# A change to a kernel

A Trainium2 kernel in Tile for eight cores. Each change is traced through the code before it is run; then its result is given, and at the end why.

## The inputs

From the reference program:

~~~python
kernel_name = 'mk_prb_d1_jaxref_r8_58ccf2'
~~~

The reference program's inputs, by name, type and shape, before any split over the cores:

~~~text
L0_attn_x: bfloat16 [2, 1024, 256]
L0_attn_W_q: bfloat16 [256, 256]
L0_attn_W_k: bfloat16 [256, 64]
L0_attn_W_v: bfloat16 [256, 64]
L0_attn_W_o: bfloat16 [256, 256]
L0_ffn_Wr: bfloat16 [256, 8]
L0_ffn_Wg: bfloat16 [8, 256, 256]
L0_ffn_Wu: bfloat16 [8, 256, 256]
L0_ffn_Wd: bfloat16 [8, 256, 256]
~~~

## The kernel

This version passes the check below.

~~~python
import math
import ml_dtypes
import numpy as np
import concourse.bass as bass
from concourse import mybir
BF = mybir.dt.bfloat16
F32 = mybir.dt.float32
ACT = mybir.ActivationFunctionType
ALU = mybir.AluOpType
AX = mybir.AxisListType
S = 1024
D = 256
NH = 16
NKV = 4
HD = 16
NE = 8
LIMIT = 7.0
EPS = 1e-5
def input_shard_spec():
    return {"L0_attn_x": ("core_a", None, None)}
def rope_tables():
    pos = np.arange(S, dtype=np.float64)
    half = HD // 2
    freq = 1.0 / 10000.0 ** (np.arange(half) / half)
    ang = pos[None, :] * freq[:, None]
    c = np.repeat(np.cos(ang), 2, axis=0)
    s = np.repeat(np.sin(ang), 2, axis=0)
    csk = np.tile(np.concatenate([c, s], 0), (4, 1))
    cos = np.tile(c, (8, 1))
    sin = np.tile(s, (8, 1))
    csk2 = np.concatenate([csk, csk], 1).astype(ml_dtypes.bfloat16)
    cs = np.stack([cos, sin], 1).astype(ml_dtypes.bfloat16)
    return csk2, cs
def kernel(tc, ins, outs):
    nc = tc.nc
    x_d = ins["L0_attn_x"]
    out_d = outs[0]
    csk_np, cs_np = rope_tables()
    csk_d = nc.inline_tensor(csk_np, name="rope_k")
    cs_d = nc.inline_tensor(cs_np, name="rope_q")
    id_d = nc.inline_tensor(np.eye(128).astype(ml_dtypes.bfloat16), name="ident128")
    from contextlib import ExitStack
    with ExitStack() as st:
        const = st.enter_context(tc.sbuf_pool(name="const", bufs=1))
        work = st.enter_context(tc.sbuf_pool(name="work", bufs=2))
        epool = st.enter_context(tc.sbuf_pool(name="epool", bufs=4))
        ps = st.enter_context(tc.psum_pool(name="ps", bufs=1))
        def sc_tile(dt=F32, shape=None):
            return ps.tile(shape or [128, 2, 512], dt, tag="sc", bufs=3, name="sc")
        def ff_tile(shape, dt=F32):
            return ps.tile(shape, dt, tag="ff", bufs=1, name="ff")
        pid = nc.sync.partition_id()
        x_sb = const.tile([128, 8, D], BF, name="x_sb")
        offs = [nc.sync.snap(((pid + b) % 4) * 256) for b in range(4)]
        for b in range(4):
            nc.sync.dma_start(
                out=x_sb[:, 2 * b:2 * b + 2, :],
                in_=x_d[0, bass.ds(offs[b], 256), :].rearrange("(t p) d -> p t d", p=128))
        csk = const.tile([128, S], BF, name="csk")
        cs = const.tile([128, 2, 256], BF, name="cs")
        nc.sync.dma_start(out=cs[:], in_=cs_d[:, :, bass.ds(offs[0], 256)])
        nc.sync.dma_start(out=csk[:], in_=csk_d[:, bass.ds(offs[0], S)])
        wq = const.tile([128, 2, D], BF, name="wq")
        wk = const.tile([128, 2, 64], BF, name="wk")
        wv = const.tile([128, 2, 64], BF, name="wv")
        wr = const.tile([128, 2, NE], BF, name="wr")
        wo = const.tile([128, 2, D], BF, name="wo")
        ident = const.tile([128, 128], BF, name="ident")
        kp = "(k p) n -> p k n"
        nc.scalar.dma_start(out=wq[:], in_=ins["L0_attn_W_q"].rearrange(kp, p=128))
        nc.scalar.dma_start(out=wk[:], in_=ins["L0_attn_W_k"].rearrange(kp, p=128))
        nc.scalar.dma_start(out=ident[:], in_=id_d[:, :])
        nc.scalar.dma_start(out=wv[:], in_=ins["L0_attn_W_v"].rearrange(kp, p=128))
        nc.scalar.dma_start(out=wr[:], in_=ins["L0_ffn_Wr"].rearrange(kp, p=128))
        wg = const.tile([128, NE, 2, D], BF, name="wg")
        wu = const.tile([128, NE, 2, D], BF, name="wu")
        wd = const.tile([128, NE, 2, D], BF, name="wd")
        for e0 in range(0, NE, 2):
            for w, nm in ((wg, "L0_ffn_Wg"), (wu, "L0_ffn_Wu")):
                nc.sync.dma_start(out=w[:, e0:e0 + 2], in_=ins[nm][e0:e0 + 2].rearrange("e (k p) n -> p e k n", p=128))
        nc.sync.dma_start(out=wd[:], in_=ins["L0_ffn_Wd"].rearrange("e (k p) n -> p e k n", p=128))
        nc.sync.dma_start(out=wo[:], in_=ins["L0_attn_W_o"].rearrange(kp, p=128))
        eps_t = const.tile([128, 1], F32, name="eps_t")
        nc.vector.memset(eps_t[:], EPS)
        ones = const.tile([128, 128], BF, name="ones")
        nc.vector.memset(ones[:], 1.0)
        vaug = const.tile([128, 8, NKV, HD + 1], BF, name="vaug")
        nc.vector.memset(vaug[:], 1.0)
        wqa = const.tile([128, 2, NH, 2, HD], BF, name="wqa")
        wqb = const.tile([128, 2, NH, 2, HD], BF, name="wqb")
        wq_h = wq[:].rearrange("p k (h d) -> p (k h) d", d=HD)
        wqa_v = wqa[:].rearrange("p k h u d -> p (k h) u d")
        wqb_v = wqb[:].rearrange("p k h u (i two) -> p (k h) u i two", two=2)
        wq_p = wq[:].rearrange("p k (h i two) -> p (k h) i two", two=2, i=8)
        for u in range(2):
            nc.gpsimd.tensor_copy(out=wqa_v[:, :, u, :], in_=wq_h)
            nc.gpsimd.tensor_scalar(out=wqb_v[:, :, u, :, 0], in0=wq_p[:, :, :, 1], scalar1=-1.0, scalar2=0.0, op0=ALU.mult, op1=ALU.add)
            nc.gpsimd.tensor_copy(out=wqb_v[:, :, u, :, 1], in_=wq_p[:, :, :, 0])
        wkx = const.tile([128, 2, NKV, 2, HD], BF, name="wkx")
        wk_h = wk[:].rearrange("p k (h d) -> p (k h) d", d=HD)
        wkx_v = wkx[:].rearrange("p k h u d -> p (k h) u d")
        wkx_p = wkx[:].rearrange("p k h u (i two) -> p (k h) u i two", two=2)
        wk_p = wk[:].rearrange("p k (h i two) -> p (k h) i two", two=2, i=8)
        nc.vector.tensor_copy(out=wkx_v[:, :, 0, :], in_=wk_h)
        nc.vector.tensor_scalar(out=wkx_p[:, :, 1, :, 0], in0=wk_p[:, :, :, 1], scalar1=-1.0, scalar2=None, op0=ALU.mult)
        nc.vector.tensor_copy(out=wkx_p[:, :, 1, :, 1], in_=wk_p[:, :, :, 0])
        stats = const.tile([128, 8, 6], F32, name="stats")
        mv = const.tile([128, 8, 2], F32, name="mv")
        rstd = const.tile([128, 8], F32, name="rstd")
        nmr = const.tile([128, 8], F32, name="nmr")
        xn = const.tile([128, 8, D], BF, name="xn")
        xnT = const.tile([128, 2, S], BF, name="xnT")
        xT = const.tile([128, 2, 256], BF, name="xT")
        def ln_block(b):
            t0, t1 = 2 * b, 2 * b + 2
            for t in range(t0, t1):
                nc.vector.bn_stats(out=stats[:, t, :], in_=x_sb[:, t, :])
            for t in range(t0, t1):
                nc.vector.bn_aggr(out=mv[:, t, :], in_=stats[:, t, :])
            nc.scalar.activation(rstd[:, t0:t1], mv[:, t0:t1, 1], ACT.Sqrt, bias=eps_t[:], scale=1.0)
            nc.vector.reciprocal(rstd[:, t0:t1], rstd[:, t0:t1])
            nc.vector.scalar_tensor_tensor(nmr[:, t0:t1], mv[:, t0:t1, 0], -1.0, rstd[:, t0:t1], ALU.mult, ALU.mult)
            nc.vector.tensor_scalar(out=xn[:, t0, :], in0=x_sb[:, t0, :], scalar1=rstd[:, t0:t0 + 1], scalar2=nmr[:, t0:t0 + 1], op0=ALU.mult, op1=ALU.add)
            nc.scalar.activation(xn[:, t0 + 1, :], x_sb[:, t0 + 1, :], ACT.Identity, bias=nmr[:, t0 + 1:t0 + 2], scale=rstd[:, t0 + 1:t0 + 2])
        def transposes(dst, src, tiles):
            n = len(tiles)
            pt = sc_tile(BF, [128, 2, n, 128])
            for k in range(2):
                for j, t in enumerate(tiles):
                    nc.tensor.transpose(pt[:, k, j, :], src[:, t, k * 128:(k + 1) * 128], ident[:])
            nc.vector.tensor_copy(out=dst, in_=pt[:].rearrange("p k t c -> p k (t c)"))
        kk = const.tile([128, S], BF, name="kk")
        def kproj(c0, n):
            pk = sc_tile(F32, [128, n])
            for k in range(2):
                nc.tensor.matmul(pk[:], wkx[:, k].rearrange("p h u d -> p (h u d)"), xnT[:, k, c0:c0 + n], start=(k == 0), stop=(k == 1))
            nc.vector.tensor_tensor(kk[:, c0:c0 + n], pk[:], csk[:, c0:c0 + n], ALU.mult)
        def vproj(t0, n):
            pv = sc_tile(F32, [128, n, 64])
            for t in range(n):
                for k in range(2):
                    nc.tensor.matmul(pv[:, t, :], xnT[:, k, (t0 + t) * 128:(t0 + t + 1) * 128], wv[:, k, :], start=(k == 0), stop=(k == 1))
            nc.vector.tensor_copy(out=vaug[:, t0:t0 + n, :, 0:HD], in_=pv[:].rearrange("p t (g d) -> p t g d", d=HD))
        qq = const.tile([128, 4, 256], BF, name="qq")
        qa = const.tile([128, 4, 256], BF, name="qa")
        qb = const.tile([128, 4, 256], BF, name="qb")
        def qproj():
            for wsrc, dst, ci in ((wqa, qa, 0), (wqb, qb, 1)):
                pq = sc_tile(F32, [128, 4, 256])
                for rep in range(4):
                    for k in range(2):
                        nc.tensor.matmul(pq[:, rep, :], wsrc[:, k, rep * 4:rep * 4 + 4].rearrange("p h u d -> p (h u d)"), xnT[:, k, 0:256], start=(k == 0), stop=(k == 1))
                nc.vector.tensor_tensor(dst[:], pq[:], cs[:, ci, :].unsqueeze(1).to_broadcast([128, 4, 256]), ALU.mult)
            nc.vector.tensor_tensor(qq[:], qa[:], qb[:], ALU.add)
        ln_block(0)
        transposes(xnT[:, :, 0:256], xn, [0, 1])
        kproj(0, 256)
        qproj()
        for b in range(1, 4):
            ln_block(b)
        for b in range(1, 4):
            transposes(xnT[:, :, 256 * b:256 * b + 256], xn, [2 * b, 2 * b + 1])
            kproj(256 * b, 256)
        vproj(0, 8)
        transposes(xT[:], x_sb, [0, 1])
        prt = ff_tile([128, 3, NE])
        for t in range(2):
            for k in range(2):
                nc.tensor.matmul(prt[:, t, :], xT[:, k, t * 128:(t + 1) * 128], wr[:, k, :], start=(k == 0), stop=(k == 1))
        for k in range(2):
            nc.tensor.matmul(prt[:, 2, :], ones[:], wr[:, k, :], start=(k == 0), stop=(k == 1))
        rt = const.tile([128, 3, NE], F32, name="rt")
        nc.vector.tensor_copy(out=rt[:], in_=prt[:])
        lg = const.tile([128, 2, NE], F32, name="lg")
        mx = const.tile([128, 2, 8], F32, name="mx")
        negm = const.tile([128, 2], F32, name="negm")
        for t in range(2):
            nc.vector.tensor_scalar(out=negm[:, t:t + 1], in0=mv[:, t, 0:1], scalar1=-1.0, scalar2=None, op0=ALU.mult)
            nc.vector.scalar_tensor_tensor(lg[:, t, :], rt[:, 2, :], negm[:, t:t + 1], rt[:, t, :], ALU.mult, ALU.add)
            nc.vector.tensor_scalar(out=lg[:, t, :], in0=lg[:, t, :], scalar1=rstd[:, t:t + 1], scalar2=None, op0=ALU.mult)
            nc.vector.max(out=mx[:, t, :], in_=lg[:, t, :])
        ex = const.tile([128, 2, NE], F32, name="ex")
        msk = const.tile([128, 2, NE], F32, name="msk")
        nm1 = const.tile([128, 2], F32, name="nm1")
        den2 = const.tile([128, 2], F32, name="den2")
        wgt = const.tile([128, 2, NE], BF, name="wgt")
        nc.vector.tensor_scalar(out=nm1[:], in0=mx[:, :, 0], scalar1=-1.0, scalar2=None, op0=ALU.mult)
        for t in range(2):
            nc.scalar.activation(ex[:, t, :], lg[:, t, :], ACT.Exp, bias=nm1[:, t:t + 1], scale=1.0)
            nc.vector.scalar_tensor_tensor(msk[:, t, :], lg[:, t, :], mx[:, t, 1:2], ex[:, t, :], ALU.is_ge, ALU.mult)
        nc.vector.tensor_reduce(out=den2[:], in_=msk[:], axis=AX.X, op=ALU.add)
        nc.vector.reciprocal(den2[:], den2[:])
        nc.vector.tensor_tensor(wgt[:], msk[:], den2[:].unsqueeze(2).to_broadcast([128, 2, NE]), ALU.mult)
        wbc = const.tile([128, NE, 256], BF, name="wbc")
        for e0 in range(0, NE, 4):
            pw = sc_tile(F32, [128, 4, 256])
            for e in range(4):
                for t in range(2):
                    nc.tensor.matmul(pw[:, e, t * 128:(t + 1) * 128], wgt[:, t, e0 + e:e0 + e + 1].to_broadcast([128, 128]), ident[:], start=True, stop=True)
            nc.vector.tensor_scalar(out=wbc[:, e0:e0 + 4, :], in0=pw[:], scalar1=0.5, scalar2=None, op0=ALU.mult)
        act_t = const.tile([128, 2, NE, 2, 128], BF, name="act_t")
        fin = const.tile([128, 2, D], BF, name="fin")
        attn = const.tile([128, 2, NH, HD], BF, name="attn")
        def ffn_piece(h, e):
            gu = ff_tile([128, 2, 2, 128])
            for m, w in enumerate((wg, wu)):
                for c in range(2):
                    for k in range(2):
                        nc.tensor.matmul(gu[:, m, c, :], w[:, e, k, c * 128:(c + 1) * 128], xnT[:, k, h * 128:(h + 1) * 128], start=(k == 0), stop=(k == 1))
            g = work.tile([128, 2, 128], BF, tag="g", bufs=3, name="g")
            u = work.tile([128, 2, 128], BF, tag="u", bufs=3, name="u")
            nc.vector.tensor_copy(out=g[:], in_=gu[:, 0])
            nc.vector.tensor_tensor(u[:], gu[:, 1], wbc[:, e, h * 128:(h + 1) * 128].unsqueeze(1).to_broadcast([128, 2, 128]), ALU.mult)
            t = work.tile([128, 2, 128], F32, tag="t", bufs=3, name="t")
            nc.scalar.activation(t[:], g[:], ACT.Tanh, scale=0.5)
            a = work.tile([128, 2, 128], BF, tag="a", bufs=3, name="a")
            nc.vector.scalar_tensor_tensor(a[:], t[:], 1.0, g[:], ALU.add, ALU.mult)
            nc.vector.tensor_scalar(out=a[:], in0=a[:], scalar1=2 * LIMIT, scalar2=-2 * LIMIT, op0=ALU.min, op1=ALU.max)
            nc.gpsimd.tensor_tensor(act_t[:, h, e], a[:], u[:], ALU.mult)
        def down(h):
            o = ff_tile([128, D])
            for e in range(NE):
                for c in range(2):
                    nc.tensor.matmul(o[:], act_t[:, h, e, c, :], wd[:, e, c, :], start=(e == 0 and c == 0), stop=False)
            return o
        def scores(h, kt):
            bufs = [sc_tile(), sc_tile()]
            for g in range(4):
                p0 = 32 * g
                nc.tensor.matmul(bufs[g // 2][:, g % 2, :], kk[p0:p0 + 32, kt * 128:(kt + 1) * 128], qq[p0:p0 + 32, :, h * 128:(h + 1) * 128], start=True, stop=True)
            return bufs
        def expo(sc):
            e = epool.tile([128, 2, 4, 128], BF, tag="e", name="e")
            nc.scalar.activation(e[:].rearrange("p g r q -> p (g r q)"), sc[:].rearrange("p g q -> p (g q)"), ACT.Exp, scale=0.25)
            return e
        def av_step(av, e, kt, pair):
            for gi in range(2):
                g = 2 * pair + gi
                for rep in range(4):
                    hd = rep * 4 + g
                    nc.tensor.matmul(av[:, hd, :], e[:, gi, rep, :], vaug[:, kt, g, :], start=(kt == 0 and pair == 0 and gi == 0 and rep == 0), stop=(kt == 7), skip_group_check=True)
        def attn_norm(h, av):
            rec = work.tile([128, NH], F32, tag="rec", name="rec")
            nc.vector.reciprocal(rec[:], av[:, :, HD])
            nc.vector.tensor_tensor(attn[:, h], av[:, :, 0:HD], rec[:].unsqueeze(2).to_broadcast([128, NH, HD]), ALU.mult)
        def attn_out(h, o):
            pt = sc_tile(BF, [128, 2, 128])
            av_flat = attn[:, h].rearrange("p n d -> p (n d)")
            for k in range(2):
                nc.tensor.transpose(pt[:, k, :], av_flat[:, k * 128:(k + 1) * 128], ident[:])
            aT = work.tile([128, 2, 128], BF, tag="aT", name="aT")
            nc.vector.tensor_copy(out=aT[:], in_=pt[:])
            for k in range(2):
                nc.tensor.matmul(o[:], aT[:, k, :], wo[:, k, :], start=False, stop=(k == 1))
            nc.vector.tensor_tensor(fin[:, h, :], o[:], x_sb[:, h, :], ALU.add)
        for h in range(2):
            av = ps.tile([128, NH, HD + 1], F32, tag="av", bufs=1, name="av")
            nxt = scores(h, 0)
            for kt in range(8):
                cur = nxt
                es = [expo(cur[0]), expo(cur[1])]
                if kt < 7:
                    nxt = scores(h, kt + 1)
                for p in range(2):
                    av_step(av, es[p], kt, p)
                ffn_piece(h, kt)
            o = down(h)
            attn_norm(h, av)
            attn_out(h, o)
        every = const.tile([128, 8, 2, D], BF, name="every")
        with tc.collective(replica_groups=[list(range(8))], shared_outs=[every[:]], sems=1) as cc:
            (recv,) = cc.sems
            cc.remote_dma_broadcast_einops(every[:].rearrange("p r t d -> p r (t d)"), fin[:].rearrange("p t d -> p (t d)"), remote_sem=recv, repeat="R p f -> S p R f")
            cc.wait_inc(recv, 16, acquire=[every[:]])
        nc.sync.dma_start(out=out_d.rearrange("b (r t p) d -> p (b r) t d", p=128, t=2), in_=every[:])
~~~

## The check

Each version is built for the chip and then run in the instruction-level simulator with its race detector on. The run must end, and the outputs must be finite and agree with the reference within bounds. A version can fail by a data race, a semaphore race, a deadlock, NaN or inf, wrong values, a read of memory that it has not written, or a refusal by the build. The simulator fills memory that was never written with NaN and refuses most reads of bytes that still belong to an earlier tile. Tile gives a tile its slot at its first write; tiles of one tag take their slots in the order in which the code first writes them, while other ready work may be reordered; a deadlock over slots is found when the kernel is built.

## Change 1, to the kernel above

~~~diff
--- before.py
+++ after.py
@@ -42,24 +42,27 @@
     from contextlib import ExitStack
     with ExitStack() as st:
         const = st.enter_context(tc.sbuf_pool(name="const", bufs=1))
-        work = st.enter_context(tc.sbuf_pool(name="work", bufs=2))
-        epool = st.enter_context(tc.sbuf_pool(name="epool", bufs=4))
+        work = st.enter_context(tc.sbuf_pool(name="work", bufs=3))
+        epool = st.enter_context(tc.sbuf_pool(name="epool", bufs=8))
         ps = st.enter_context(tc.psum_pool(name="ps", bufs=1))
-        def sc_tile(dt=F32, shape=None):
-            return ps.tile(shape or [128, 2, 512], dt, tag="sc", bufs=3, name="sc")
-        def ff_tile(shape, dt=F32):
-            return ps.tile(shape, dt, tag="ff", bufs=1, name="ff")
+        count = [0]
+        def bank(b, shape, dt=F32):
+            count[0] += 1
+            return ps.tile(shape, dt, offset=2048 * b, name="ps%d" % count[0])
+        x_sb = const.tile([128, 8, D], BF, name="x_sb")
+        cs = const.tile([128, 2, 256], BF, name="cs")
+        csk = const.tile([128, S], BF, name="csk")
         pid = nc.sync.partition_id()
-        x_sb = const.tile([128, 8, D], BF, name="x_sb")
-        offs = [nc.sync.snap(((pid + b) % 4) * 256) for b in range(4)]
-        for b in range(4):
-            nc.sync.dma_start(
-                out=x_sb[:, 2 * b:2 * b + 2, :],
-                in_=x_d[0, bass.ds(offs[b], 256), :].rearrange("(t p) d -> p t d", p=128))
-        csk = const.tile([128, S], BF, name="csk")
-        cs = const.tile([128, 2, 256], BF, name="cs")
-        nc.sync.dma_start(out=cs[:], in_=cs_d[:, :, bass.ds(offs[0], 256)])
-        nc.sync.dma_start(out=csk[:], in_=csk_d[:, bass.ds(offs[0], S)])
+        off = nc.sync.snap((pid % 4) * 256)
+        def load_x(b, o):
+            nc.sync.dma_start(out=x_sb[:, 2 * b:2 * b + 2, :], in_=x_d[0, bass.ds(o, 256), :].rearrange("(t p) d -> p t d", p=128))
+        load_x(0, off)
+        offs = [off] + [nc.sync.snap(((pid + b) % 4) * 256) for b in range(1, 4)]
+        load_x(1, offs[1])
+        nc.sync.dma_start(out=cs[:], in_=cs_d[:, :, bass.ds(off, 256)])
+        nc.sync.dma_start(out=csk[:], in_=csk_d[:, bass.ds(off, S)])
+        load_x(2, offs[2])
+        load_x(3, offs[3])
         wq = const.tile([128, 2, D], BF, name="wq")
         wk = const.tile([128, 2, 64], BF, name="wk")
         wv = const.tile([128, 2, 64], BF, name="wv")
@@ -75,35 +78,17 @@
         wg = const.tile([128, NE, 2, D], BF, name="wg")
         wu = const.tile([128, NE, 2, D], BF, name="wu")
         wd = const.tile([128, NE, 2, D], BF, name="wd")
+        ek = "e (k p) n -> p e k n"
         for e0 in range(0, NE, 2):
-            for w, nm in ((wg, "L0_ffn_Wg"), (wu, "L0_ffn_Wu")):
-                nc.sync.dma_start(out=w[:, e0:e0 + 2], in_=ins[nm][e0:e0 + 2].rearrange("e (k p) n -> p e k n", p=128))
-        nc.sync.dma_start(out=wd[:], in_=ins["L0_ffn_Wd"].rearrange("e (k p) n -> p e k n", p=128))
+            for w, nm in ((wg, "L0_ffn_Wg"), (wu, "L0_ffn_Wu"), (wd, "L0_ffn_Wd")):
+                nc.sync.dma_start(out=w[:, e0:e0 + 2], in_=ins[nm][e0:e0 + 2].rearrange(ek, p=128))
         nc.sync.dma_start(out=wo[:], in_=ins["L0_attn_W_o"].rearrange(kp, p=128))
         eps_t = const.tile([128, 1], F32, name="eps_t")
-        nc.vector.memset(eps_t[:], EPS)
         ones = const.tile([128, 128], BF, name="ones")
-        nc.vector.memset(ones[:], 1.0)
         vaug = const.tile([128, 8, NKV, HD + 1], BF, name="vaug")
-        nc.vector.memset(vaug[:], 1.0)
         wqa = const.tile([128, 2, NH, 2, HD], BF, name="wqa")
         wqb = const.tile([128, 2, NH, 2, HD], BF, name="wqb")
-        wq_h = wq[:].rearrange("p k (h d) -> p (k h) d", d=HD)
-        wqa_v = wqa[:].rearrange("p k h u d -> p (k h) u d")
-        wqb_v = wqb[:].rearrange("p k h u (i two) -> p (k h) u i two", two=2)
-        wq_p = wq[:].rearrange("p k (h i two) -> p (k h) i two", two=2, i=8)
-        for u in range(2):
-            nc.gpsimd.tensor_copy(out=wqa_v[:, :, u, :], in_=wq_h)
-            nc.gpsimd.tensor_scalar(out=wqb_v[:, :, u, :, 0], in0=wq_p[:, :, :, 1], scalar1=-1.0, scalar2=0.0, op0=ALU.mult, op1=ALU.add)
-            nc.gpsimd.tensor_copy(out=wqb_v[:, :, u, :, 1], in_=wq_p[:, :, :, 0])
         wkx = const.tile([128, 2, NKV, 2, HD], BF, name="wkx")
-        wk_h = wk[:].rearrange("p k (h d) -> p (k h) d", d=HD)
-        wkx_v = wkx[:].rearrange("p k h u d -> p (k h) u d")
-        wkx_p = wkx[:].rearrange("p k h u (i two) -> p (k h) u i two", two=2)
-        wk_p = wk[:].rearrange("p k (h i two) -> p (k h) i two", two=2, i=8)
-        nc.vector.tensor_copy(out=wkx_v[:, :, 0, :], in_=wk_h)
-        nc.vector.tensor_scalar(out=wkx_p[:, :, 1, :, 0], in0=wk_p[:, :, :, 1], scalar1=-1.0, scalar2=None, op0=ALU.mult)
-        nc.vector.tensor_copy(out=wkx_p[:, :, 1, :, 1], in_=wk_p[:, :, :, 0])
         stats = const.tile([128, 8, 6], F32, name="stats")
         mv = const.tile([128, 8, 2], F32, name="mv")
         rstd = const.tile([128, 8], F32, name="rstd")
@@ -111,120 +96,154 @@
         xn = const.tile([128, 8, D], BF, name="xn")
         xnT = const.tile([128, 2, S], BF, name="xnT")
         xT = const.tile([128, 2, 256], BF, name="xT")
-        def ln_block(b):
-            t0, t1 = 2 * b, 2 * b + 2
-            for t in range(t0, t1):
-                nc.vector.bn_stats(out=stats[:, t, :], in_=x_sb[:, t, :])
-            for t in range(t0, t1):
-                nc.vector.bn_aggr(out=mv[:, t, :], in_=stats[:, t, :])
+        kk = const.tile([128, S], BF, name="kk")
+        qq = const.tile([128, 4, 256], BF, name="qq")
+        lg = const.tile([128, 2, NE], F32, name="lg")
+        wgt = const.tile([128, 2, NE], BF, name="wgt")
+        wbc = const.tile([128, NE, 256], BF, name="wbc")
+        act_t = const.tile([128, 2, NE, 2, 128], BF, name="act_t")
+        fin = const.tile([128, 2, D], BF, name="fin")
+        attn = const.tile([128, 2, NH, HD], BF, name="attn")
+        every = const.tile([128, 2, 8, D], BF, name="every")
+        def prep_weights():
+            nc.gpsimd.memset(eps_t[:], EPS)
+            nc.gpsimd.memset(ones[:], 1.0)
+            nc.gpsimd.memset(vaug[:, :, :, HD:HD + 1], 1.0)
+            wqa_v = wqa[:].rearrange("p k h u d -> p (k h) u d")
+            wq_h = wq[:].rearrange("p k (h d) -> p (k h) d", d=HD).unsqueeze(2).to_broadcast([128, 2 * NH, 2, HD])
+            nc.scalar.copy(out=wqa_v, in_=wq_h)
+            wqb_v = wqb[:].rearrange("p k h u (i two) -> p (k h) u i two", two=2)
+            wq_p = wq[:].rearrange("p k (h i two) -> p (k h) i two", two=2, i=8)
+            for u in range(2):
+                nc.gpsimd.tensor_copy(out=wqb_v[:, :, u, :, 1], in_=wq_p[:, :, :, 0])
+                nc.vector.tensor_scalar(out=wqb_v[:, :, u, :, 0], in0=wq_p[:, :, :, 1], scalar1=-1.0, scalar2=None, op0=ALU.mult)
+            wkx_v = wkx[:].rearrange("p k h u d -> p (k h) u d")
+            wkx_p = wkx[:].rearrange("p k h u (i two) -> p (k h) u i two", two=2)
+            wk_h = wk[:].rearrange("p k (h d) -> p (k h) d", d=HD)
+            wk_p = wk[:].rearrange("p k (h i two) -> p (k h) i two", two=2, i=8)
+            nc.vector.tensor_copy(out=wkx_v[:, :, 0, :], in_=wk_h)
+            nc.vector.tensor_scalar(out=wkx_p[:, :, 1, :, 0], in0=wk_p[:, :, :, 1], scalar1=-1.0, scalar2=None, op0=ALU.mult)
+            nc.vector.tensor_copy(out=wkx_p[:, :, 1, :, 1], in_=wk_p[:, :, :, 0])
+        def ln_stats(t):
+            nc.vector.bn_stats(out=stats[:, t, :], in_=x_sb[:, t, :])
+        def ln_aggr(t):
+            nc.vector.bn_aggr(out=mv[:, t, :], in_=stats[:, t, :])
+        def ln_sqrt(t0, t1):
             nc.scalar.activation(rstd[:, t0:t1], mv[:, t0:t1, 1], ACT.Sqrt, bias=eps_t[:], scale=1.0)
+        def ln_rstd(t0, t1):
             nc.vector.reciprocal(rstd[:, t0:t1], rstd[:, t0:t1])
             nc.vector.scalar_tensor_tensor(nmr[:, t0:t1], mv[:, t0:t1, 0], -1.0, rstd[:, t0:t1], ALU.mult, ALU.mult)
-            nc.vector.tensor_scalar(out=xn[:, t0, :], in0=x_sb[:, t0, :], scalar1=rstd[:, t0:t0 + 1], scalar2=nmr[:, t0:t0 + 1], op0=ALU.mult, op1=ALU.add)
-            nc.scalar.activation(xn[:, t0 + 1, :], x_sb[:, t0 + 1, :], ACT.Identity, bias=nmr[:, t0 + 1:t0 + 2], scale=rstd[:, t0 + 1:t0 + 2])
-        def transposes(dst, src, tiles):
+        def ln_norm(eng, t):
+            if eng is nc.scalar:
+                eng.activation(xn[:, t, :], x_sb[:, t, :], ACT.Identity, bias=nmr[:, t:t + 1], scale=rstd[:, t:t + 1])
+            else:
+                eng.tensor_scalar(out=xn[:, t, :], in0=x_sb[:, t, :], scalar1=rstd[:, t:t + 1], scalar2=nmr[:, t:t + 1], op0=ALU.mult, op1=ALU.add)
+        def transposes(b, dst, src, tiles, eng):
             n = len(tiles)
-            pt = sc_tile(BF, [128, 2, n, 128])
-            for k in range(2):
-                for j, t in enumerate(tiles):
+            pt = bank(b, [128, 2, n, 128], BF)
+            for j, t in enumerate(tiles):
+                for k in range(2):
                     nc.tensor.transpose(pt[:, k, j, :], src[:, t, k * 128:(k + 1) * 128], ident[:])
-            nc.vector.tensor_copy(out=dst, in_=pt[:].rearrange("p k t c -> p k (t c)"))
-        kk = const.tile([128, S], BF, name="kk")
-        def kproj(c0, n):
-            pk = sc_tile(F32, [128, n])
+            view = pt[:].rearrange("p k t c -> p k (t c)")
+            if eng is nc.scalar:
+                eng.copy(out=dst, in_=view)
+            else:
+                eng.tensor_copy(out=dst, in_=view)
+        def kproj(b, c0, n):
+            pk = bank(b, [128, n])
             for k in range(2):
                 nc.tensor.matmul(pk[:], wkx[:, k].rearrange("p h u d -> p (h u d)"), xnT[:, k, c0:c0 + n], start=(k == 0), stop=(k == 1))
-            nc.vector.tensor_tensor(kk[:, c0:c0 + n], pk[:], csk[:, c0:c0 + n], ALU.mult)
-        def vproj(t0, n):
-            pv = sc_tile(F32, [128, n, 64])
+            return lambda: nc.vector.tensor_tensor(kk[:, c0:c0 + n], pk[:], csk[:, c0:c0 + n], ALU.mult)
+        def vproj(b, t0, n):
+            pv = bank(b, [128, n, 64])
             for t in range(n):
                 for k in range(2):
                     nc.tensor.matmul(pv[:, t, :], xnT[:, k, (t0 + t) * 128:(t0 + t + 1) * 128], wv[:, k, :], start=(k == 0), stop=(k == 1))
-            nc.vector.tensor_copy(out=vaug[:, t0:t0 + n, :, 0:HD], in_=pv[:].rearrange("p t (g d) -> p t g d", d=HD))
-        qq = const.tile([128, 4, 256], BF, name="qq")
-        qa = const.tile([128, 4, 256], BF, name="qa")
-        qb = const.tile([128, 4, 256], BF, name="qb")
-        def qproj():
-            for wsrc, dst, ci in ((wqa, qa, 0), (wqb, qb, 1)):
-                pq = sc_tile(F32, [128, 4, 256])
-                for rep in range(4):
-                    for k in range(2):
-                        nc.tensor.matmul(pq[:, rep, :], wsrc[:, k, rep * 4:rep * 4 + 4].rearrange("p h u d -> p (h u d)"), xnT[:, k, 0:256], start=(k == 0), stop=(k == 1))
-                nc.vector.tensor_tensor(dst[:], pq[:], cs[:, ci, :].unsqueeze(1).to_broadcast([128, 4, 256]), ALU.mult)
-            nc.vector.tensor_tensor(qq[:], qa[:], qb[:], ALU.add)
-        ln_block(0)
-        transposes(xnT[:, :, 0:256], xn, [0, 1])
-        kproj(0, 256)
-        qproj()
-        for b in range(1, 4):
-            ln_block(b)
-        for b in range(1, 4):
-            transposes(xnT[:, :, 256 * b:256 * b + 256], xn, [2 * b, 2 * b + 1])
-            kproj(256 * b, 256)
-        vproj(0, 8)
-        transposes(xT[:], x_sb, [0, 1])
-        prt = ff_tile([128, 3, NE])
-        for t in range(2):
+            return lambda: nc.scalar.copy(out=vaug[:, t0:t0 + n, :, 0:HD], in_=pv[:].rearrange("p t (g d) -> p t g d", d=HD))
+        def qproj(b, h, second):
+            pq = bank(b, [128, 4, 128])
+            src = wqb if second else wqa
+            for rep in range(4):
+                for k in range(2):
+                    lhsT = src[:, k, rep * 4:rep * 4 + 4].rearrange("p h u d -> p (h u d)")
+                    nc.tensor.matmul(pq[:, rep, :], lhsT, xnT[:, k, h * 128:(h + 1) * 128], start=(k == 0), stop=(k == 1))
+            q = work.tile([128, 4, 128], BF, tag="q%d" % second, bufs=2, name="q%d" % second)
+            tab = cs[:, 1 if second else 0, h * 128:(h + 1) * 128].unsqueeze(1).to_broadcast([128, 4, 128])
+            return q, lambda: nc.vector.tensor_tensor(q[:], pq[:], tab, ALU.mult)
+        def qadd(h, qa, qb):
+            nc.vector.tensor_tensor(qq[:, :, h * 128:(h + 1) * 128], qa[:], qb[:], ALU.add)
+        def router_logits(b):
+            prt = bank(b, [128, 3, NE])
+            for t in range(2):
+                for k in range(2):
+                    nc.tensor.matmul(prt[:, t, :], xT[:, k, t * 128:(t + 1) * 128], wr[:, k, :], start=(k == 0), stop=(k == 1))
             for k in range(2):
-                nc.tensor.matmul(prt[:, t, :], xT[:, k, t * 128:(t + 1) * 128], wr[:, k, :], start=(k == 0), stop=(k == 1))
-        for k in range(2):
-            nc.tensor.matmul(prt[:, 2, :], ones[:], wr[:, k, :], start=(k == 0), stop=(k == 1))
-        rt = const.tile([128, 3, NE], F32, name="rt")
-        nc.vector.tensor_copy(out=rt[:], in_=prt[:])
-        lg = const.tile([128, 2, NE], F32, name="lg")
-        mx = const.tile([128, 2, 8], F32, name="mx")
-        negm = const.tile([128, 2], F32, name="negm")
-        for t in range(2):
-            nc.vector.tensor_scalar(out=negm[:, t:t + 1], in0=mv[:, t, 0:1], scalar1=-1.0, scalar2=None, op0=ALU.mult)
-            nc.vector.scalar_tensor_tensor(lg[:, t, :], rt[:, 2, :], negm[:, t:t + 1], rt[:, t, :], ALU.mult, ALU.add)
-            nc.vector.tensor_scalar(out=lg[:, t, :], in0=lg[:, t, :], scalar1=rstd[:, t:t + 1], scalar2=None, op0=ALU.mult)
-            nc.vector.max(out=mx[:, t, :], in_=lg[:, t, :])
-        ex = const.tile([128, 2, NE], F32, name="ex")
-        msk = const.tile([128, 2, NE], F32, name="msk")
-        nm1 = const.tile([128, 2], F32, name="nm1")
-        den2 = const.tile([128, 2], F32, name="den2")
-        wgt = const.tile([128, 2, NE], BF, name="wgt")
-        nc.vector.tensor_scalar(out=nm1[:], in0=mx[:, :, 0], scalar1=-1.0, scalar2=None, op0=ALU.mult)
-        for t in range(2):
-            nc.scalar.activation(ex[:, t, :], lg[:, t, :], ACT.Exp, bias=nm1[:, t:t + 1], scale=1.0)
-            nc.vector.scalar_tensor_tensor(msk[:, t, :], lg[:, t, :], mx[:, t, 1:2], ex[:, t, :], ALU.is_ge, ALU.mult)
-        nc.vector.tensor_reduce(out=den2[:], in_=msk[:], axis=AX.X, op=ALU.add)
-        nc.vector.reciprocal(den2[:], den2[:])
-        nc.vector.tensor_tensor(wgt[:], msk[:], den2[:].unsqueeze(2).to_broadcast([128, 2, NE]), ALU.mult)
-        wbc = const.tile([128, NE, 256], BF, name="wbc")
-        for e0 in range(0, NE, 4):
-            pw = sc_tile(F32, [128, 4, 256])
-            for e in range(4):
+                nc.tensor.matmul(prt[:, 2, :], ones[:], wr[:, k, :], start=(k == 0), stop=(k == 1))
+            rt = const.tile([128, 3, NE], F32, name="rt")
+            mx = const.tile([128, 2, 8], F32, name="mx")
+            negm = const.tile([128, 2], F32, name="negm")
+            nm1 = const.tile([128, 2], F32, name="nm1")
+            nc.vector.tensor_copy(out=rt[:], in_=prt[:])
+            nc.vector.tensor_scalar(out=negm[:], in0=mv[:, 0:2, 0], scalar1=-1.0, scalar2=None, op0=ALU.mult)
+            for t in range(2):
+                nc.vector.scalar_tensor_tensor(lg[:, t, :], rt[:, 2, :], negm[:, t:t + 1], rt[:, t, :], ALU.mult, ALU.add)
+            nc.vector.tensor_tensor(lg[:], lg[:], rstd[:, 0:2].unsqueeze(2).to_broadcast([128, 2, NE]), ALU.mult)
+            for t in range(2):
+                nc.vector.max(out=mx[:, t, :], in_=lg[:, t, :])
+            nc.vector.tensor_scalar(out=nm1[:], in0=mx[:, :, 0], scalar1=-1.0, scalar2=None, op0=ALU.mult)
+            return mx, nm1
+        def router_exp(nm1):
+            ex = const.tile([128, 2, NE], F32, name="ex")
+            for t in range(2):
+                nc.scalar.activation(ex[:, t, :], lg[:, t, :], ACT.Exp, bias=nm1[:, t:t + 1], scale=1.0)
+            return ex
+        def router_weights(mx, ex):
+            msk = const.tile([128, 2, NE], F32, name="msk")
+            den2 = const.tile([128, 2], F32, name="den2")
+            for t in range(2):
+                nc.vector.scalar_tensor_tensor(msk[:, t, :], lg[:, t, :], mx[:, t, 1:2], ex[:, t, :], ALU.is_ge, ALU.mult)
+            nc.vector.tensor_reduce(out=den2[:], in_=msk[:], axis=AX.X, op=ALU.add)
+            nc.vector.reciprocal(den2[:], den2[:])
+            nc.vector.tensor_tensor(wgt[:], msk[:], den2[:].unsqueeze(2).to_broadcast([128, 2, NE]), ALU.mult)
+        def w_broadcast(b, e0):
+            pw = bank(b, [128, 2, 256])
+            for e in range(2):
                 for t in range(2):
                     nc.tensor.matmul(pw[:, e, t * 128:(t + 1) * 128], wgt[:, t, e0 + e:e0 + e + 1].to_broadcast([128, 128]), ident[:], start=True, stop=True)
-            nc.vector.tensor_scalar(out=wbc[:, e0:e0 + 4, :], in0=pw[:], scalar1=0.5, scalar2=None, op0=ALU.mult)
-        act_t = const.tile([128, 2, NE, 2, 128], BF, name="act_t")
-        fin = const.tile([128, 2, D], BF, name="fin")
-        attn = const.tile([128, 2, NH, HD], BF, name="attn")
-        def ffn_piece(h, e):
-            gu = ff_tile([128, 2, 2, 128])
+            nc.vector.tensor_scalar(out=wbc[:, e0:e0 + 2, :], in0=pw[:], scalar1=0.5, scalar2=None, op0=ALU.mult)
+        def ffn_mm(p):
+            h, e = divmod(p, NE)
+            gu = bank(7, [128, 2, 2, 128])
             for m, w in enumerate((wg, wu)):
                 for c in range(2):
                     for k in range(2):
                         nc.tensor.matmul(gu[:, m, c, :], w[:, e, k, c * 128:(c + 1) * 128], xnT[:, k, h * 128:(h + 1) * 128], start=(k == 0), stop=(k == 1))
-            g = work.tile([128, 2, 128], BF, tag="g", bufs=3, name="g")
-            u = work.tile([128, 2, 128], BF, tag="u", bufs=3, name="u")
-            nc.vector.tensor_copy(out=g[:], in_=gu[:, 0])
-            nc.vector.tensor_tensor(u[:], gu[:, 1], wbc[:, e, h * 128:(h + 1) * 128].unsqueeze(1).to_broadcast([128, 2, 128]), ALU.mult)
-            t = work.tile([128, 2, 128], F32, tag="t", bufs=3, name="t")
-            nc.scalar.activation(t[:], g[:], ACT.Tanh, scale=0.5)
-            a = work.tile([128, 2, 128], BF, tag="a", bufs=3, name="a")
-            nc.vector.scalar_tensor_tensor(a[:], t[:], 1.0, g[:], ALU.add, ALU.mult)
+            return gu
+        def ffn_evac(p, gu):
+            g = work.tile([128, 2, 2, 128], BF, tag="gu", name="gu_sb")
+            nc.vector.tensor_copy(out=g[:], in_=gu[:])
+            return g
+        def ffn_tanh(g):
+            t = work.tile([128, 2, 128], F32, tag="t", name="t")
+            nc.scalar.activation(t[:], g[:, 0], ACT.Tanh, scale=0.5)
+            return t
+        def ffn_post(p, g, t, eng):
+            h, e = divmod(p, NE)
+            a = work.tile([128, 2, 128], BF, tag="a", name="a")
+            nc.vector.scalar_tensor_tensor(a[:], t[:], 1.0, g[:, 0], ALU.add, ALU.mult)
             nc.vector.tensor_scalar(out=a[:], in0=a[:], scalar1=2 * LIMIT, scalar2=-2 * LIMIT, op0=ALU.min, op1=ALU.max)
-            nc.gpsimd.tensor_tensor(act_t[:, h, e], a[:], u[:], ALU.mult)
-        def down(h):
-            o = ff_tile([128, D])
-            for e in range(NE):
-                for c in range(2):
-                    nc.tensor.matmul(o[:], act_t[:, h, e, c, :], wd[:, e, c, :], start=(e == 0 and c == 0), stop=False)
-            return o
-        def scores(h, kt):
-            bufs = [sc_tile(), sc_tile()]
+            uw = work.tile([128, 2, 128], BF, tag="uw", name="uw")
+            wb = wbc[:, e, h * 128:(h + 1) * 128].unsqueeze(1).to_broadcast([128, 2, 128])
+            eng.tensor_tensor(uw[:], g[:, 1], wb, ALU.mult)
+            eng.tensor_tensor(act_t[:, h, e], a[:], uw[:], ALU.mult)
+        DS = D - HD
+        def down(p, o):
+            h, e = divmod(p, NE)
+            for c in range(2):
+                nc.tensor.matmul(o, act_t[:, h, e, c, :], wd[:, e, c, 0:DS], start=False, stop=True, skip_group_check=True)
+        def scores(s):
+            h, kt = divmod(s, 8)
+            bufs = [bank(2 * ((2 * s + j) % 3), [128, 2, 512]) for j in range(2)]
             for g in range(4):
                 p0 = 32 * g
                 nc.tensor.matmul(bufs[g // 2][:, g % 2, :], kk[p0:p0 + 32, kt * 128:(kt + 1) * 128], qq[p0:p0 + 32, :, h * 128:(h + 1) * 128], start=True, stop=True)
@@ -233,43 +252,156 @@
             e = epool.tile([128, 2, 4, 128], BF, tag="e", name="e")
             nc.scalar.activation(e[:].rearrange("p g r q -> p (g r q)"), sc[:].rearrange("p g q -> p (g q)"), ACT.Exp, scale=0.25)
             return e
-        def av_step(av, e, kt, pair):
+        def av_step(step, e, av):
+            kt, pair = divmod(step % 16, 2)
             for gi in range(2):
                 g = 2 * pair + gi
                 for rep in range(4):
                     hd = rep * 4 + g
-                    nc.tensor.matmul(av[:, hd, :], e[:, gi, rep, :], vaug[:, kt, g, :], start=(kt == 0 and pair == 0 and gi == 0 and rep == 0), stop=(kt == 7), skip_group_check=True)
+                    nc.tensor.matmul(av[:, hd * (HD + 1):(hd + 1) * (HD + 1)], e[:, gi, rep, :], vaug[:, kt, g, :], start=(step % 16 == 0 and gi == 0 and rep == 0), stop=True, skip_group_check=True)
+        NA = NH * (HD + 1)
         def attn_norm(h, av):
+            view = av[:, 0:NA].rearrange("p (n d) -> p n d", d=HD + 1)
             rec = work.tile([128, NH], F32, tag="rec", name="rec")
-            nc.vector.reciprocal(rec[:], av[:, :, HD])
-            nc.vector.tensor_tensor(attn[:, h], av[:, :, 0:HD], rec[:].unsqueeze(2).to_broadcast([128, NH, HD]), ALU.mult)
-        def attn_out(h, o):
-            pt = sc_tile(BF, [128, 2, 128])
-            av_flat = attn[:, h].rearrange("p n d -> p (n d)")
+            nc.vector.reciprocal(rec[:], view[:, :, HD])
+            nc.vector.tensor_tensor(attn[:, h], view[:, :, 0:HD], rec[:].unsqueeze(2).to_broadcast([128, NH, HD]), ALU.mult)
+        def attn_out(h, av, b1, b2):
+            o = av[:, NA:512]
+            o2 = bank(b2, [128, HD])
+            for e in range(NE):
+                for c in range(2):
+                    nc.tensor.matmul(o2[:], act_t[:, h, e, c, :], wd[:, e, c, DS:D], start=(e == 0 and c == 0), stop=False)
+            pt = bank(b1, [128, 2, 128], BF)
+            flat = attn[:, h].rearrange("p n d -> p (n d)")
             for k in range(2):
-                nc.tensor.transpose(pt[:, k, :], av_flat[:, k * 128:(k + 1) * 128], ident[:])
+                nc.tensor.transpose(pt[:, k, :], flat[:, k * 128:(k + 1) * 128], ident[:])
             aT = work.tile([128, 2, 128], BF, tag="aT", name="aT")
             nc.vector.tensor_copy(out=aT[:], in_=pt[:])
             for k in range(2):
-                nc.tensor.matmul(o[:], aT[:, k, :], wo[:, k, :], start=False, stop=(k == 1))
-            nc.vector.tensor_tensor(fin[:, h, :], o[:], x_sb[:, h, :], ALU.add)
-        for h in range(2):
-            av = ps.tile([128, NH, HD + 1], F32, tag="av", bufs=1, name="av")
-            nxt = scores(h, 0)
-            for kt in range(8):
-                cur = nxt
-                es = [expo(cur[0]), expo(cur[1])]
-                if kt < 7:
-                    nxt = scores(h, kt + 1)
-                for p in range(2):
-                    av_step(av, es[p], kt, p)
-                ffn_piece(h, kt)
-            o = down(h)
-            attn_norm(h, av)
-            attn_out(h, o)
-        every = const.tile([128, 8, 2, D], BF, name="every")
-        with tc.collective(replica_groups=[list(range(8))], shared_outs=[every[:]], sems=1) as cc:
-            (recv,) = cc.sems
-            cc.remote_dma_broadcast_einops(every[:].rearrange("p r t d -> p r (t d)"), fin[:].rearrange("p t d -> p (t d)"), remote_sem=recv, repeat="R p f -> S p R f")
-            cc.wait_inc(recv, 16, acquire=[every[:]])
-        nc.sync.dma_start(out=out_d.rearrange("b (r t p) d -> p (b r) t d", p=128, t=2), in_=every[:])
+                nc.tensor.matmul(o, aT[:, k, :], wo[:, k, 0:DS], start=False, stop=True, skip_group_check=True)
+            for k in range(2):
+                nc.tensor.matmul(o2[:], aT[:, k, :], wo[:, k, DS:D], start=False, stop=(k == 1))
+            nc.vector.tensor_tensor(fin[:, h, 0:DS], o, x_sb[:, h, 0:DS], ALU.add)
+            nc.vector.tensor_tensor(fin[:, h, DS:D], o2[:], x_sb[:, h, DS:D], ALU.add)
+        def exchange(h):
+            with tc.collective(replica_groups=[list(range(8))], shared_outs=[every[:, h]], sems=1) as cc:
+                (recv,) = cc.sems
+                cc.remote_dma_broadcast_einops(every[:, h], fin[:, h], remote_sem=recv, repeat="R p f -> S p R f")
+                cc.wait_inc(recv, 16, acquire=[every[:, h]])
+            nc.sync.dma_start(out=out_d.rearrange("b (r t p) d -> t p (b r) d", p=128, t=2)[h], in_=every[:, h])
+        E = mybir.EngineType
+        with tc.manual_schedule(engines={E.PE, E.Activation, E.DVE, E.Pool}):
+            prep_weights()
+            ln_stats(0)
+            ln_aggr(0)
+            ln_sqrt(0, 1)
+            ln_stats(1)
+            ln_aggr(1)
+            ln_rstd(0, 1)
+            ln_norm(nc.vector, 0)
+            transposes(4, xnT[:, :, 0:128], xn, [0], nc.scalar)
+            ln_stats(2)
+            ln_stats(3)
+            k0 = kproj(5, 0, 128)
+            qa, qam = qproj(6, 0, 0)
+            qb, qbm = qproj(7, 0, 1)
+            ln_aggr(2)
+            ln_aggr(3)
+            ln_sqrt(1, 4)
+            k0()
+            qam()
+            ln_rstd(1, 4)
+            for t in range(1, 4):
+                ln_norm(nc.scalar, t)
+            qbm()
+            qadd(0, qa, qb)
+            sc = scores(0)
+            for t in range(4, 8):
+                ln_stats(t)
+            for t in range(4, 8):
+                ln_aggr(t)
+            ln_sqrt(4, 8)
+            ln_rstd(4, 8)
+            for t in range(4, 8):
+                ln_norm(nc.gpsimd, t)
+            transposes(4, xnT[:, :, 128:512], xn, [1, 2, 3], nc.vector)
+            km = kproj(5, 128, 384)
+            km()
+            es = {}
+            es[0] = expo(sc[0])
+            vm = vproj(6, 0, 4)
+            vm()
+            qa, qam = qproj(7, 1, 0)
+            qam()
+            qb, qbm = qproj(6, 1, 1)
+            qbm()
+            qadd(1, qa, qb)
+            es[1] = expo(sc[1])
+            sc = scores(1)
+            transposes(7, xT[:], x_sb, [0, 1], nc.vector)
+            transposes(6, xnT[:, :, 512:1024], xn, [4, 5, 6, 7], nc.vector)
+            mx, nm1 = router_logits(7)
+            km = kproj(7, 512, 512)
+            km()
+            ex = router_exp(nm1)
+            router_weights(mx, ex)
+            vm = vproj(6, 4, 4)
+            vm()
+            gu = ffn_mm(0)
+            g = ffn_evac(0, gu)
+            t = ffn_tanh(g)
+            pend = (0, g, t)
+            w_broadcast(6, 0)
+            w_broadcast(7, 2)
+            w_broadcast(6, 4)
+            w_broadcast(7, 6)
+            sched = {w: w + 1 for w in range(0, 8)}
+            sched.update({w: w for w in range(9, 16)})
+            av = None
+            done = 0
+            for w in range(0, 16):
+                if w > 0:
+                    es[2 * w] = expo(sc[0])
+                    if w == 8:
+                        av_step(15, es[15], av)
+                        attn_norm(0, av)
+                    elif w != 9:
+                        av_step(2 * w - 1, es[2 * w - 1], av)
+                p = sched.get(w)
+                gu = ffn_mm(p) if p is not None else None
+                if pend is not None:
+                    ffn_post(*pend, nc.gpsimd if pend[0] < 8 else nc.vector)
+                if w > 0:
+                    nsc = scores(w + 1) if w < 15 else None
+                    es[2 * w + 1] = expo(sc[1])
+                    sc = nsc
+                if w == 0:
+                    av = bank(6, [128, 512])
+                    av_step(0, es[0], av)
+                elif w == 8:
+                    attn_out(0, av, 7, 7)
+                    exchange(0)
+                elif w == 9:
+                    av = bank(6, [128, 512])
+                    for s_ in (16, 17, 18):
+                        av_step(s_, es[s_], av)
+                else:
+                    av_step(2 * w, es[2 * w], av)
+                if pend is not None and w != 8:
+                    down(pend[0], av[:, NA:512])
+                held = pend if w == 8 else None
+                if w == 9:
+                    down(8, av[:, NA:512])
+                if gu is not None:
+                    g = ffn_evac(p, gu)
+                    t = ffn_tanh(g)
+                    pend = (p, g, t)
+                else:
+                    pend = None
+            av_step(31, es[31], av)
+            if pend is not None:
+                ffn_post(*pend, nc.vector)
+                down(pend[0], av[:, NA:512])
+            attn_norm(1, av)
+            attn_out(1, av, 0, 2)
+            exchange(1)
~~~

### Trace

1. Hunks in order.
   - Pools: `work` goes to 3 buffers and `epool` to 8. The tags `sc`, `ff` and `av` are replaced by `bank(b, shape, dt)`, which places a fresh PSUM tile at `offset=2048 * b`.
   - Loads: the x blocks are interleaved with `cs` and `csk`. `wd` is loaded in expert pairs.
   - Weight preparation moves into `prep_weights`, with memsets on GpSimd and one ScalarE broadcast copy.
   - Layernorm is split per tile. `transposes`, `kproj`, `vproj` and `qproj` take a bank number, and some return a closure for the evacuation.
   - Router helpers are split, and `w_broadcast` handles two experts per bank.
   - FFN is split into `ffn_mm` (bank 7), `ffn_evac`, `ffn_tanh` and `ffn_post`. `down` accumulates 240 columns beside the attention sums in the `av` tile.
   - `attn_out` takes `b1` and `b2` and opens an extra tile `o2` for the last 16 columns.
   - `exchange(h)` runs once per half, and `every` becomes [128, 2, 8, D].
   - Four engines follow `tc.manual_schedule`, so program order there is as written.

2. Early data. Are all inputs of the first reads written? `eps_t`, `ones` and the ones column of `vaug` are memset in `prep_weights`. `vproj` fills columns 0:HD for t 0..3 and then 4..7, so `vaug` is whole. `wqa` is covered by the broadcast copy, `wqb` by the two u trips at both i parities, and `wkx` by three writes. rstd 0, 1..3 and 4..7 are each written before their `ln_norm`. The router reads `mv[:, 0:2, 0]` and `rstd[:, 0:2]` after both exist.

3. Prologue banks. `k0`, `qam` and `qbm` sit in banks 5, 6 and 7 while `transposes(4, ...)` sits in 4, all apart. `scores(0)` takes `2 * ((2 * s + j) % 3)`, which gives banks 0-1 and 2-3. The next `transposes(4, xnT[:, :, 128:512], ...)` holds 2 x 3 x 128 x 2 = 1536 bytes, and the four-tile one holds 2048, exactly one bank. `qproj(7, 1, 0)` and `qproj(6, 1, 1)` each have their evacuation written before that bank's next tile. `scores(1)` takes 4-5 and 0-1; bank 0's earlier tile was read by `es[0] = expo(sc[0])`, written before it.

4. Score rotation in the loop. At w=1, `es[2]` reads bank 4, then `scores(2)` writes 2 and 4, then `es[3]` reads bank 0. Bank 2's old tile was read by `es[1]`. At w=8, `es[16]` reads bank 2 (16 % 3 = 1), `scores(9)` writes 0 and 2, and `es[17]` reads bank 4. At w=15 no new scores are written. Every reuse follows the reader of the old tile, so three double banks suffice. Exponent tiles: at w=9 the live ones are 16, 17, 18 and 19, four of eight slots.

5. The shared bank 6. Does one group's start wipe the other's sums? NA = 16 x 17 = 272 and 512 - 272 = 240 = `DS`. Only the first matmul of `av_step(0)` and of `av_step(16)` has start true. As the Trainium skill's PSUM page says, that clears the bits of the whole bank, after which matmuls without the flag overwrite where clear and add where set. `down(0)` follows `av_step(0)`, and `down(8)` follows `av_step(16)`. The columns are disjoint, so both groups survive.

6. Expert bookkeeping. w=0 runs `ffn_mm(1)` and `down(0)`; w=7 runs `ffn_mm(8)` and `down(7)`. w=8 has no p, posts piece 8 and skips `down`; w=9 runs `down(8)` and `ffn_mm(9)`; w=15 runs `ffn_mm(15)` and `down(14)`; the tail runs `down(15)`. Each piece is summed once, in its own half. Bank 7 is evacuated within its trip by `ffn_evac`, before the next `ffn_mm`.

7. `attn_out(0, av, 7, 7)` at w=8. Both bank arguments are 7. `o2 = bank(b2, [128, HD])` is placed at byte 14336 and first written by `nc.tensor.matmul(o2[:], act_t[:, h, e, c, :], ..., start=(e == 0 and c == 0), stop=False)`, sixteen matmuls. Then `pt = bank(b1, [128, 2, 128], BF)` is placed at the same byte 14336, 512 bytes long, over the 64 bytes of `o2`. Can `pt` get its place while `o2` is alive?

8. The accesses of `o2` do not end before `pt`. After the transposes come `nc.tensor.matmul(o2[:], aT[:, k, :], wo[:, k, DS:D], start=False, stop=(k == 1))` and the read `nc.vector.tensor_tensor(fin[:, h, DS:D], o2[:], ...)`. A tile is released only after all its accessors, so the release of `o2` waits for that add. The add waits for the matmul from `aT`; `aT` is copied out of `pt`; and `pt` is first written by the transposes, which need the bytes of `o2` released. PE order adds the same knot, since the transposes stand ahead of the later `o2` matmuls in the queue. That is a closed cycle with no way out on any schedule.

9. Might the two tiles be different places? `offset=2048 * b` with b=7 for both gives one bank, and the second call `attn_out(1, av, 0, 2)` shows distinct arguments are needed for distinct places. In that second call `pt` is in bank 0 and `o2` in bank 2, both past their score tiles, so no cycle arises there. Were the overlap let through instead, the transposes would overwrite `o2` and the later `o2` accesses would touch bytes now of another tile; that is the less likely form.

10. The exchange. Each half has its own `every[:, h]` and `fin[:, h]`, one semaphore per collective, and `wait_inc(recv, 16, acquire=...)` before the output DMA. `fin[:, 0]` is complete before `exchange(0)` in program order. How the collective's own instructions interleave with the manual schedule is not in the printed lines.

11. Weighing. Data preparation, score rotation and the shared accumulator close on their lines. The certain fault is in step 8: `pt` waits for the release of `o2`, and the last uses of `o2` wait for `pt`. It is met while slots are assigned, before any simulation. The forecast is a deadlock found at the build; a read of another tile's bytes in bank 7 is the second possibility.

Verdict before the run: it deadlocks (chance of passing: 4 in 100).

### Result

The version deadlocked.

~~~text
concourse.bass_interp.DeadlockException: Deadlock detected!
Tile ps50_803 (needed by I-804, InstMatmult from kernel.py::277) is waiting for a slot of tag 'offset=14336 bytes=2048 bufs=1 align_bytes=32' of pool 'ps' (bufs=1); all of that tag's slots are held by ps49_786.
If the tiles on a line above must be live at the same time, raise bufs= for their tag or give some of them another tag.
If tiles on the same bytes must be live at the same time, give one of them other bytes, for example with offset= or a larger ring window.
Core 0, ins I-805, InstMatmult from kernel.py::277 deadlocked waiting for instruction I-804, InstMatmult from kernel.py::277 to start in instruction I-805
Core 0, ins I-807, InstTensorCopy from kernel.py::279 deadlocked waiting for instruction I-805, InstMatmult from kernel.py::277 to complete in instruction I-807
Core 0, ins I-807, InstTensorCopy from kernel.py::279 deadlocked waiting for instruction I-804, InstMatmult from kernel.py::277 to complete in instruction I-807
Core 0, ins I-808, InstMatmult from kernel.py::281 deadlocked waiting for instruction I-807, InstTensorCopy from kernel.py::279 to complete in instruction I-808
Core 0, ins I-808, InstMatmult from kernel.py::281 deadlocked waiting for instruction I-805, InstMatmult from kernel.py::277 to start in instruction I-808
Core 0, ins I-809, InstMatmult from kernel.py::281 deadlocked waiting for instruction I-807, InstTensorCopy from kernel.py::279 to complete in instruction I-809
Core 0, ins I-809, InstMatmult from kernel.py::281 deadlocked waiting for instruction I-808, InstMatmult from kernel.py::281 to start in instruction I-809
Core 0, ins I-810, InstMatmult from kernel.py::283 deadlocked waiting for instruction I-807, InstTensorCopy from kernel.py::279 to complete in instruction I-810
Core 0, ins I-810, InstMatmult from kernel.py::283 deadlocked waiting for instruction I-809, InstMatmult from kernel.py::281 to start in instruction I-810
[cut]
~~~

## Trying a fix

Step 8 of the trace found this fault: ps50_803 is `pt` and ps49_786 is `o2`, both at offset=14336; I-804 is the first transpose, and I-807 to I-810 are the `aT` copy and later matmuls. `pt` needs another bank; 4 is idle from `es[17]` until `scores(10)`.

~~~diff
--- before.py
+++ after.py
@@ -380,5 +380,5 @@
                     av_step(0, es[0], av)
                 elif w == 8:
-                    attn_out(0, av, 7, 7)
+                    attn_out(0, av, 4, 7)
                     exchange(0)
                 elif w == 9:
~~~

At w=8, `scores(9)` holds banks 0-1 and 2-3, `av` bank 6 and `o2` bank 7. Bank 4's score tile is read by `es[17]` before `attn_out`, and `scores(10)` takes it after `aT` is copied, so no cycle remains. No PSUM is added, and the transposes clear no written-bits of `o2`. The second call already uses separate banks. The remaining risk is a hidden fault in the first exchange, inside the manual schedule. Chance of passing: 85 in 100.

The patched version passed the check.

The run confirms that a bank of its own for `pt` ends the deadlock and that the first exchange passes inside the manual schedule; the patched version was not run on a chip. The patch cures the fault for the check. It gives up bank 7 for `pt`: the transposes at w=8 now wait for `es[17]`, and `scores(10)` waits for the `aT` copy. Moving `o2` to bank 4 instead is another place to mend, untried.

## Why change 1 failed

The deciding rule is Tile's: a tile keeps its slot until all its accessors are done, and here the last accessors of `o2` need `pt`, which needs that slot. The one-slot limit stands in the message. Before the change the sums lay in the `ff` tag and `pt` in `sc`, so they shared no slot.

On a chip. The build stops while the instructions are being ordered, so no program exists and nothing reaches a chip.

The trace in hindsight. Steps 7 and 8 decided it. Step 9 left open that the overlap might be let through instead; the message settles that the second tile waits for the slot. Step 10 left the collective's interleaving to lines not printed; the patched version changes nothing there and passes, so in the simulator that doubt is closed. The second possibility, a read of another tile's bytes in bank 7, did not occur, and in the patched version `o2` and `pt` are alive together in different banks.

To carry over. When tiles are moved to places fixed by `offset=`, check for each call's actual arguments whether a tile has uses that depend on a second tile first written later on overlapping bytes, or that a fixed engine order puts behind that tile's accesses. If so, the second waits for the first's release, and the first for the second.
